# Bias and edge-count terms of the GRU update moved from the matmul to VectorE, with the update pipeline reordered across DVE, Pool and PE

A Trainium2 kernel in raw Bass, reviewed for correctness before it was run.

## The reference

~~~python
import numpy as np
import jax
import jax.numpy as jnp
def _softmax(x, axis=-1):
    return jax.nn.softmax(x, axis=axis)
def _gelu(x):
    return jax.nn.gelu(x, approximate=True)
def _silu(x):
    return jax.nn.silu(x)
def _sigmoid(x):
    return jax.nn.sigmoid(x)
def _layernorm(x, axis=-1, eps=1e-05):
    m = jnp.mean(x, axis=axis, keepdims=True)
    v = jnp.var(x, axis=axis, keepdims=True)
    return (x - m) / jnp.sqrt(v + eps)
def _scatter_add(tgt, idx, src, axis=0):
    return tgt.at[idx].add(src)
def _segment_sum(src, seg, n):
    return jax.ops.segment_sum(src, seg, n)
kernel_name = 'mk_gnn_preln_d1_gnn_r32_331491'
def setup_inputs(seed: int=0):
    np.random.seed(seed)
    _w = jnp.asarray
    def _rec_inputs():
        import jax
        import jax.numpy as jnp
        _gk = jax.random.key(seed)
        x = -8.776e-05 + 1 * jax.random.normal(jax.random.fold_in(_gk, 1), (3125, 256), jnp.float32)
        src = jax.random.randint(jax.random.fold_in(_gk, 2), (50000,), 0, 3125, jnp.int32)
        dst = jnp.minimum((3125 * jax.random.uniform(jax.random.fold_in(_gk, 3), (50000,)) ** 2.0).astype(jnp.int32), 99999)
        _o = jnp.argsort(dst, stable=True)
        src = src[_o]
        dst = dst[_o]
        edge_attr_64 = 0.000279952 + 1.00013 * jax.random.normal(jax.random.fold_in(_gk, 11), (50000, 64), jnp.float32)
        return (x, src, dst, edge_attr_64)
    x, src, dst, edge_attr_64 = _rec_inputs()
    def _L0_gnn_setup():
        import jax, jax.numpy as jnp
        import numpy as np
        N, E, H, ED = (625, 10000, 256, 64)
        key = jax.random.key(seed)
        ks = jax.random.split(key, 12)
        def init_w(k, shape, fan_in):
            return (jax.random.normal(k, shape, jnp.float32) / np.sqrt(fan_in)).astype(jnp.float32)
        h = jax.random.normal(ks[0], (N, H), jnp.float32)
        edge_indices = jax.random.randint(ks[1], (2, E), 0, N, jnp.int32)
        edge_attr = jax.random.normal(ks[2], (E, ED), jnp.float32)
        din = 2 * H + ED
        W1 = init_w(ks[3], (H, din), din)
        b1 = jnp.zeros((H,), jnp.float32)
        W2 = init_w(ks[4], (H, H), H)
        b2 = jnp.zeros((H,), jnp.float32)
        W_ih = init_w(ks[5], (3 * H, H), H)
        b_ih = jnp.zeros((3 * H,), jnp.float32)
        W_hh = init_w(ks[6], (3 * H, H), H)
        b_hh = jnp.zeros((3 * H,), jnp.float32)
        return {'h': h, 'edge_indices': edge_indices, 'edge_attr': edge_attr, 'W1': W1, 'b1': b1, 'W2': W2, 'b2': b2, 'W_ih': W_ih, 'b_ih': b_ih, 'W_hh': W_hh, 'b_hh': b_hh}
    _L0_gnn_all = _L0_gnn_setup()
    _L0_gnn_in = {k: v for k, v in _L0_gnn_all.items() if k in ('W1', 'b1', 'W2', 'b2', 'W_ih', 'b_ih', 'W_hh', 'b_hh')}
    del _L0_gnn_all
    return {'x': x, 'src': src, 'dst': dst, 'edge_attr_64': edge_attr_64, 'L0_gnn_W1': _L0_gnn_in['W1'], 'L0_gnn_b1': _L0_gnn_in['b1'], 'L0_gnn_W2': _L0_gnn_in['W2'], 'L0_gnn_b2': _L0_gnn_in['b2'], 'L0_gnn_W_ih': _L0_gnn_in['W_ih'], 'L0_gnn_b_ih': _L0_gnn_in['b_ih'], 'L0_gnn_W_hh': _L0_gnn_in['W_hh'], 'L0_gnn_b_hh': _L0_gnn_in['b_hh']}
def reference(x, src, dst, edge_attr_64, L0_gnn_W1, L0_gnn_b1, L0_gnn_W2, L0_gnn_b2, L0_gnn_W_ih, L0_gnn_b_ih, L0_gnn_W_hh, L0_gnn_b_hh):
    import jax
    import jax.numpy as jnp
    def _L0_gnn_ref(h, edge_indices, edge_attr, W1, b1, W2, b2, W_ih, b_ih, W_hh, b_hh):
        import jax, jax.numpy as jnp
        import numpy as np
        N, E, H, ED = (625, 10000, 256, 64)
        row, col = (edge_indices[0], edge_indices[1])
        edge_in = jnp.concatenate([h[row], h[col], edge_attr], axis=-1)
        msg = jax.nn.relu(edge_in @ W1.T + b1) @ W2.T + b2
        agg = jax.ops.segment_sum(msg, row, num_segments=h.shape[0])
        gx = agg @ W_ih.T + b_ih
        gh = h @ W_hh.T + b_hh
        xr, xz, xn = jnp.split(gx, 3, axis=-1)
        hr, hz, hn = jnp.split(gh, 3, axis=-1)
        r = jax.nn.sigmoid(xr + hr)
        z = jax.nn.sigmoid(xz + hz)
        n = jnp.tanh(xn + r * hn)
        h_new = (1.0 - z) * n + z * h
        return h_new
    edge_index = jnp.stack([src, dst])
    h = jnp.maximum(_layernorm(x, axis=-1), 0.0)
    x = x + _L0_gnn_ref(h, edge_index, edge_attr_64, L0_gnn_W1, L0_gnn_b1, L0_gnn_W2, L0_gnn_b2, L0_gnn_W_ih, L0_gnn_b_ih, L0_gnn_W_hh, L0_gnn_b_hh)
    return x
_drawn_inputs = setup_inputs
def setup_inputs(seed=0):
    import zlib
    import numpy as np
    out = dict(_drawn_inputs(seed))
    spreads = {'L0_gnn_b1': (0.0, 0.1),
     'L0_gnn_b2': (0.0, 0.1),
     'L0_gnn_b_ih': (0.0, 0.537),
     'L0_gnn_b_hh': (0.0, 0.655)}
    factors = {}
    for name, (base, spread) in spreads.items():
        noise = np.random.default_rng([zlib.crc32(name.encode()), seed]).standard_normal(out[name].shape)
        drawn = base * np.exp(spread * noise) if base else spread * noise
        out[name] = jnp.asarray(drawn.astype(out[name].dtype))
    for name, factor in factors.items():
        out[name] = (out[name] * factor).astype(out[name].dtype)
    return out
~~~

## The kernel before

This version passed the check below.

Parts that the change does not touch are left out, as marked.

~~~python
import concourse.bass as bass
from concourse import mybir
from contextlib import ExitStack
F32 = mybir.dt.float32
F32R = mybir.dt.float32r
BF16 = mybir.dt.bfloat16
I32 = mybir.dt.int32
ALU = mybir.AluOpType
ACT = mybir.ActivationFunctionType
P = 128
NODES, EDGES, H, ED = 3125, 50000, 256, 64
G3 = 3 * H
NB = -(-NODES // P)
NODES_PAD = NB * P
EC = -(-EDGES // P)
EDGES_PAD = EC * P
BINS = NB + 1
CH = 16
FULL = EC // CH
CH_LAST = EC - FULL * CH
UN = 32
NT = -(-((EDGES + NB * (P - 1)) // P) // UN) * UN
SLOTS = NT * P
TA = 3
OA = 7
GRP = 4
NG = 16
NGRP = NG // GRP
ROW = 2 * ED + 2
SW = H + 1
CX = 6
GW = G3 + H
EPS = 1e-5
UB = 6
BY_SP, BY_ACT = 9, 9
assert FULL == NB - 1 and FULL % 2 == 0 and NB % UB == 1 and UN % NG == 0
def gnn_layer(nc, x, src, dst, ea, w1pq, w1c, w2, wih, whh, b1, b2, bih, bhh, out):
    ctx = ExitStack()
    with ctx:
        def sb(name, shape, dt=F32):
            return ctx.enter_context(nc.sbuf_tensor(name, shape, dt))
        def sem(name):
            return ctx.enter_context(nc.semaphore(name))
        sorted_rows = nc.dram_tensor("sorted_rows", [SLOTS + P, ROW], F32, kind="Internal").ap()
        q_table = nc.dram_tensor("q_table", [NODES_PAD, H], F32, kind="Internal").ap()
        spill = nc.dram_tensor("spill", [NODES_PAD, GW], F32, kind="Internal").ap()
        ident = sb("ident", [P, P])
        ones = sb("ones", [P, P])
        below = sb("below", [P, P])
        zeros = sb("zeros", [P, SW])
        empty_row = sb("empty_row", [P, ROW])
        iota_i = sb("iota_i", [P, NT], I32)
        iota_f = sb("iota_f", [P, NT])
        eps_t = sb("eps_t", [P, 1])
        w1c_s = sb("w1c_s", [P, H])
        w1c_hi = sb("w1c_hi", [P, H], F32R)
        w1c_lo = sb("w1c_lo", [P, H], F32R)
        wih_s = sb("wih_s", [P, 2, G3])
        wc_s = sb("wc_s", [P, 2, G3])
        cb_s = sb("cb_s", [CX, G3], F32R)
        b1_s = sb("b1_s", [P, H])
        bhh_s = sb("bhh_s", [P, G3])
        b2_s = sb("b2_s", [P, 2])
        room = sb("room", [P, 4608])
        w1pq_s = room[:, 0:1024].rearrange("p (c n) -> p c n", c=2)
        whh_s = room[:, 1024:2560].rearrange("p (c n) -> p c n", c=2)
        w2_s = room[:, 3584:4096].rearrange("p (c n) -> p c n", c=2)
        g_tmp = room[:, 2560:2560 + 2 * GW].rearrange("p (r n) -> p r n", r=2)
        g_in = room[:, 0:3 * GW].rearrange("p (r n) -> p r n", r=3)
        x_in = room[:, 3072:3072 + 3 * H].rearrange("p (r n) -> p r n", r=3)
        src_i = sb("src_i", [P, EC], I32)
# ... lines 72 to 103 left out
        q_tmp = sb("q_tmp", [P, H])
        slot_i = sb("slot_i", [P, 2, CH], I32)
        oh = sb("oh", [P, 8, P], F32R)
        srt = sb("srt", [P, NGRP, GRP * ROW])
        ident_r = sb("ident_r", [P, P], F32R)
        tT = sb("tT", [P, 4, 2 * P], F32R)
        cnt_x = sb("cnt_x", [P, NB, CX])
        arena = sb("arena", [P, 9280])
        def cut(at, *dims):
            n = 1
            for d in dims:
                n *= d
            names = " ".join("abc"[:len(dims)])
            v = arena[:, at:at + n]
            return v if len(dims) == 1 else v.rearrange(
                f"p ({names}) -> p {names}", **{c: d for c, d in zip("abc", dims)})
        rows = cut(0, 2, CH, ROW)
        ea_in = cut(4160, 2, CH, ED)
        cwb = cut(6208, 4, G3)
        gath = cut(0, NG, H)
        m_t = cut(6208, 4, SW)
        pre = cut(7240, 4, H)
        s_in = cut(0, 3, H + CX)
        sT = cut(786, 3, H)
        rz = cut(1554, 3, 2 * H)
        nn = cut(3090, 3, H)
        upd = cut(3858, 3, H)
        o_t = cut(4626, 3, H)
        cT = sb("cT", [CX, 3, P], F32R)
        bih_s = sb("bih_s", [1, G3])
        cw_s = sb("cw_s", [1, G3])
        bank = [ctx.enter_context(nc.psum_tensor(f"bank{i}", [P, 512], F32)) for i in range(8)]
        ps_tr, ps_pre, ps_seg = bank[0:2], bank[2:6], bank[6:8]
        ps_rz, ps_n = bank[2:5], bank[5:8]
        src_in, dst_in, x_loaded = sem("src_in"), sem("dst_in"), sem("x_loaded")
        w_loaded = sem("w_loaded")
        empty_made, last_tiles = sem("empty_made"), sem("last_tiles")
# ... lines 141 to 144 left out
        pool_waited = sem("pool_waited")
        counted, summed = sem("counted"), sem("summed")
        place_step, slots_ready = sem("place_step"), sem("slots_ready")
        var_ready, std_ready, norm_ready = sem("var_ready"), sem("std_ready"), sem("norm_ready")
        wc_psum, wc_ready = sem("wc_psum"), sem("wc_ready")
        w1c_ready = sem("w1c_ready")
        cb_cut, cb_moved = sem("cb_cut"), sem("cb_moved")
        ea_loaded = [sem(f"ea_loaded{r}") for r in range(2)]
        hi_built, rows_built = sem("hi_built"), sem("rows_built")
        scattered = [sem(f"scattered{r}") for r in range(2)]
        h_ready, hT_psum, hT_ready = sem("h_ready"), sem("hT_psum"), sem("hT_ready")
        pq_psum, gh_psum = sem("pq_psum"), sem("gh_psum")
        p_ready, p_hi, p_done = sem("p_ready"), sem("p_hi"), sem("p_done")
# ... lines 158 to 165 left out
        gathered = [sem(f"gathered{g}") for g in range(NG)]
        oh_ready, tr_psum, tT_ready = sem("oh_ready"), sem("tr_psum"), sem("tT_ready")
        pre_psum, pre_ready, m_ready = sem("pre_psum"), sem("pre_ready"), sem("m_ready")
        seg_psum, s_added = sem("seg_psum"), sem("s_added")
        xu_loaded = [sem(f"xu_loaded{r}") for r in range(3)]
        gu_loaded = [sem(f"gu_loaded{r}") for r in range(3)]
        cnt_ready = sem("cnt_ready")
        s_copied, sT_psum, sT_ready = sem("s_copied"), sem("sT_psum"), sem("sT_ready")
        rz_psum, gx_psum, rz_sum, rz_ready = sem("rz_psum"), sem("gx_psum"), sem("rz_sum"), sem("rz_ready")
        rn_ready, n_sum, n_ready = sem("rn_ready"), sem("n_sum"), sem("n_ready")
        hn_ready, zd_ready, nx_ready = sem("hn_ready"), sem("zd_ready"), sem("nx_ready")
        o_ready = sem("o_ready")
        o_stored = [sem(f"o_stored{r}") for r in range(3)]
        block = ctx.enter_context(nc.Block())
        SCAT = 16 * CH
# ... lines 181 to 186 left out
        N_W = 11
        def loads_of(turn, j):
            return turn * (16 * UN // NG) + 16 * (j // NG + 1)
        def is_int(v, low):
            return isinstance(v, int) and v < low
        @block.sync
        def _(sp):
# ... lines 194 to 209 left out
            sp.wait_ge(pool_cleared, 16 * (NB - BY_SP - BY_ACT))
            sp.dma_start(xs_b[:, :, 0:H], x_v).then_inc(x_loaded, 16)
            for tile_, view in (
                (w1pq_s[:, :, :], w1pq.rearrange("(c p) n -> p c n", p=P)),
                (w1c_s[0:ED, :], w1c), (w1c_s[ED:2 * ED, :], w1c),
                (w2_s[:, :, :], w2.rearrange("(c p) n -> p c n", p=P)),
                (wih_s[:, :, :], wih.rearrange("(c p) n -> p c n", p=P)),
                (whh_s[:, :, :], whh.rearrange("(c p) n -> p c n", p=P)),
                (b1_s[:, :], b1.rearrange("(a n) -> a n", a=1).to_broadcast([P, H])),
                (bhh_s[:, :], bhh.rearrange("(a n) -> a n", a=1).to_broadcast([P, G3])),
                (b2_s[:, 0:1], b2[0:P].rearrange("(p a) -> p a", a=1)),
                (b2_s[:, 1:2], b2[P:2 * P].rearrange("(p a) -> p a", a=1)),
                (bih_s[0:1, :], bih.rearrange("(a n) -> a n", a=1)),
            ):
                sp.dma_start(tile_, view).then_inc(w_loaded, 16)
            def load_edges(k, r, loaded):
                sp.wait_ge(rows_built, loaded)
                sp.dma_start(ea_in[:, r, :, :], ea_v[:, bass.ds(k * CH, CH), :]).then_inc(ea_loaded[r], 16)
            for k in (2, 3):
                load_edges(k, k % 2, k - 1)
            sp.wait_ge(cb_cut, 1)
            for row, part in enumerate((0, 1, 0, 1, 2, 3)):
                sp.dma_start(cb_s[row:row + 1, :].bitcast(F32), cwb[0:1, part, :]).then_inc(cb_moved, 16)
            with sp.Fori(2, FULL // 2) as it:
                for r in range(2):
                    load_edges(2 * it + r, r, 2 * it + r - 1)
            sp.wait_ge(rows_built, FULL - 1)
            sp.dma_start(ea_in[:, 0, 0:CH_LAST, :], ea_v[:, FULL * CH:EC, :]).then_inc(ea_loaded[0], 16)
            sp.wait_ge(scattered[0], SCAT * (FULL // 2) + 16 * CH_LAST)
            sp.wait_ge(scattered[1], SCAT * (FULL // 2))
            def load_group(turn, g):
                sp.dma_start(srt[:, g, :].rearrange("p (t c) -> p t c", t=GRP),
                             sorted_v[:, bass.ds(turn * NG + g * GRP, GRP), :]).then_inc(srt_loaded[g], 16)
            def load_x(b, r):
                sp.dma_start(x_in[:, r, :], x_v[:, bass.ds(b, 1), :].rearrange("p b f -> p (b f)")
                             ).then_inc(xu_loaded[r], 16)
            def load_gates(b, r):
                sp.dma_start(g_in[:, r, :], spill_v[:, bass.ds(b, 1), :].rearrange("p b f -> p (b f)")
                             ).then_inc(gu_loaded[r], 16)
            for g in range(NGRP):
                load_group(0, g)
# ... lines 251 to 260 left out
            def serve_block(b, j, last):
                if not last:
                    sp.wait_ge(hn_ready, b + 1)
                    load_gates(b + 3, j % 3)
                sp.wait_ge(o_ready, b + 1)
                sp.dma_start(out_v[:, bass.ds(b, 1), :].rearrange("p b f -> p (b f)"), o_t[:, j % 3, :]
                             ).then_inc(o_stored[j % 3], 16)
# ... lines 268 to 277 left out
        def _(pool):
            pool.memset(empty_row[:, :], 0.0).then_inc(pool_step, 1)
            pool.memset(ident[:, :], 0.0).then_inc(pool_step, 1)
            pool.memset(ones[:, :], 1.0).then_inc(pool_step, 1)
            pool.memset(eps_t[:, :], EPS)
            pool.memset(bin_f[:, EC:(FULL + 1) * CH], 0.0)
            pool.memset(zeros[:, :], 0.0)
            pool.memset(cnt_x[:, :, 4:CX], 1.0)
            pool.wait_ge(pool_step, 3)
            pool.memset(empty_row[:, 2 * ED:2 * ED + 1], -1.0).then_inc(empty_made, 2)
            pool.affine_select(out=ident[:, :], in_=ident[:, :], compare_op=ALU.not_equal, fill=1.0, base=0,
                               pattern=[[-1, P]], channel_multiplier=1)
            pool.affine_select(out=below[:, :], in_=ones[:, :], compare_op=ALU.is_gt, fill=0.0, base=0,
                               pattern=[[1, P]], channel_multiplier=-1)
            pool.iota(part_i[:, :], pattern=[[1, 1]], base=0, channel_multiplier=1)
            pool.iota(iota_i[:, :], pattern=[[1, NT]], base=0, channel_multiplier=0).then_inc(consts_ready, 1)
            def scatter(r, n):
                for c in range(n):
                    pool.indirect_dma_start(
                        out=sorted_rows, out_offset=bass.IndirectOffsetOnAxis(ap=slot_i[:, r, c:c + 1], axis=0),
                        in_=rows[:, r, c, :], in_offset=None).then_inc(scattered[r], 16)
            pool.wait_ge(clear_ready, 1)
            pool.wait_ge(spare_cleared, 16)
            for b in range(BY_SP + BY_ACT, NB):
                pool.indirect_dma_start(
                    out=sorted_rows, out_offset=bass.IndirectOffsetOnAxis(ap=clear_i[:, b:b + 1], axis=0),
                    in_=empty_row[:, :], in_offset=None).then_inc(pool_cleared, 16)
            pool.wait_ge(slots_cleared, 16 * (BY_SP + BY_ACT))
            pool.wait_ge(pool_cleared, 16 * (NB - BY_SP - BY_ACT))
            with pool.Fori(0, FULL // 2) as it:
                for r in range(2):
                    pool.wait_ge(rows_built, 2 * it + (r + 1))
                    pool.sem_inc(pool_waited, 1)
                    scatter(r, CH)
            pool.wait_ge(rows_built, FULL + 1)
            scatter(0, CH_LAST)
            pool.wait_ge(cb_moved, 16 * CX)
            pool.memset(m_t[:, :, H:SW], 1.0).then_inc(m_init, 1)
            pool.wait_ge(q_stored, 16 * NB)
            def gather(turn, j):
                slot = j % NG
                g = slot // GRP
                if slot % GRP == 0:
                    pool.wait_ge(srt_loaded[g], loads_of(turn, j))
                    if not isinstance(turn, int):
                        pool.sem_inc(pool_waited, 1)
                at = (slot % GRP) * ROW + ROW - 1
                pool.indirect_dma_start(
                    out=gath[:, slot, :], out_offset=None, in_=q_table,
                    in_offset=bass.IndirectOffsetOnAxis(ap=srt[:, g, at:at + 1].bitcast(I32), axis=0),
                ).then_inc(gathered[slot], 16)
            for j in range(UN):
                gather(0, j)
            with pool.Fori(1, NT // UN) as turn:
                for j in range(UN):
                    gather(turn, j)
            def finish(b, j, stored, loads):
                r = j % 3
                pool.wait_ge(n_ready, b + 1)
                pool.wait_ge(xu_loaded[r], loads)
                if stored is not None:
                    pool.wait_ge(o_stored[r], stored)
                pool.tensor_tensor(o_t[:, r, :], nn[:, r, :], x_in[:, r, :], ALU.add).then_inc(nx_ready, 1)
                pool.wait_ge(zd_ready, b + 1)
                pool.wait_ge(nx_ready, b + 1)
                pool.tensor_tensor(o_t[:, r, :], o_t[:, r, :], upd[:, r, :], ALU.add).then_inc(o_ready, 1)
            def update_step(turn, j):
                b = turn * UB + j
                stored = turn * (16 * UB // 3) + 16 * (j // 3)
                finish(b, j, None if isinstance(stored, int) and stored == 0 else stored, stored + 16)
            for j in range(UB):
                update_step(0, j)
# ... lines 350 to 355 left out
        def _(dve):
            n_step = [0]
            def link(ins):
                n_step[0] += 1
                ins.then_inc(dve_step, 1)
                dve.wait_ge(dve_step, n_step[0])
            V = nc.vector
            dve.wait_ge(src_in, 16)
            link(V.tensor_scalar(tmp_i[:, :], src_i[:, :], 7, None, ALU.arith_shift_right))
            V.tensor_copy(bin_b[:, :], tmp_i[:, :])
            link(V.tensor_copy(bin_f[:, 0:EC], tmp_i[:, :]))
            for b in range(BINS):
                if b >= 2:
                    dve.wait_ge(counted, b - 1)
                V.tensor_scalar(junk[:, b % 2, :], bin_b[:, :], float(b), None, ALU.is_equal, ALU.add,
                                accum_out=counts[:, b:b + 1]).then_inc(counted, 1)
            link(V.tensor_scalar(tmp_i[:, :], src_i[:, :], P - 1, None, ALU.bitwise_and))
            dve.wait_ge(consts_ready, 1)
            V.tensor_copy(iota_f[:, :], iota_i[:, :])
            V.tensor_copy(part_f[:, :], part_i[:, :])
            V.tensor_copy(ident_r[:, :], ident[:, :]).then_inc(ident_ready, 1)
            link(V.tensor_copy(loc_f[:, :], tmp_i[:, :]))
            dve.wait_ge(summed, 1)
            link(V.tensor_scalar(tiles_i[:, :], bank[0][:, 0:BINS], float(P - 1), None, ALU.add))
            link(V.tensor_scalar(tiles_i[:, :], tiles_i[:, :], 7, None, ALU.arith_shift_right))
            link(V.tensor_copy(tiles_f[:, :], tiles_i[:, :]))
            link(V.tensor_tensor_scan(tiles_end[:, :], ones[:, 0:BINS], tiles_f[:, :], 0.0, ALU.mult, ALU.add))
            V.tensor_scalar(last_tile[:, :], tiles_end[:, 0:NB], -1.0, 0.0, ALU.add, ALU.max).then_inc(last_tiles, 1)
            dve.wait_ge(last_tiles, 1)
            V.tensor_scalar(clear_i[:, :], last_tile[:, :], float(P), part_f[:, :], ALU.mult, ALU.add
                            ).then_inc(clear_ready, 1)
            link(V.tensor_tensor(tile_start[:, :], tiles_end[:, :], tiles_f[:, :], ALU.subtract))
            V.memset(tile_start[:, NB:BINS], float(NT)).then_inc(start_ready, 1)
            dve.wait_ge(start_ready, 1)
# ... lines 390 to 392 left out
            def place(k, r, n, place_no):
# ... lines 394 to 408 left out
                V.tensor_reduce(slot_f[:, r, 0:n], in_bin[:, :, 0:n].rearrange("p b c -> p c b"),
                                mybir.AxisListType.X, ALU.add).then_inc(slots_ready, 1)
            def build(k, r, n, turn):
                if turn is not None:
# ... lines 413 to 419 left out
                V.tensor_tensor(rows[:, r, 0:n, ED:2 * ED], ea_in[:, r, 0:n, :], rows[:, r, 0:n, 0:ED],
                                ALU.subtract).then_inc(rows_built, 1)
            def node_block(b, r, first):
                dve.wait_ge(pq_psum, b + 1)
                if not first:
                    dve.wait_ge(p_done, b)
                V.tensor_tensor(p_tmp[:, :], bank[1][:, 0:H], b1_s[:, :], ALU.add).then_inc(p_ready, 1)
                V.tensor_copy(xs[:, bass.ds(b * SW, SW)], zeros[:, :])
                dve.wait_ge(gh_psum, b + 1)
                V.tensor_tensor(g_tmp[:, r, 0:512], bank[2][:, :], bhh_s[:, 0:512], ALU.add)
                V.tensor_tensor(g_tmp[:, r, 512:G3], bank[3][:, 0:256], bhh_s[:, 512:G3], ALU.add).then_inc(gh_ready, 1)
                dve.wait_ge(p_hi, b + 1)
                hi = p_tab[:, bass.ds(b * (2 * H), H)]
                V.tensor_tensor(p_tab[:, bass.ds(b * (2 * H) + H, H)], p_tmp[:, :], hi.bitcast(F32),
                                ALU.subtract).then_inc(p_done, 1)
            place(0, 0, CH, 0)
            build(0, 0, CH, None)
# ... lines 437 to 440 left out
            for b in range(NB):
                last = V.bn_stats(stats[:, b, :], xs_b[:, b, 0:H])
            link(last)
            for b in range(NB):
                last = V.bn_aggr(mv[:, b, :], stats[:, b:b + 1, :])
            last.then_inc(var_ready, 1)
            dve.wait_ge(w_loaded, 16 * N_W)
            link(V.tensor_copy(w1c_hi[:, :], w1c_s[:, :]))
            V.tensor_tensor(w1c_lo[:, :], w1c_s[:, :], w1c_hi[:, :].bitcast(F32), ALU.subtract).then_inc(w1c_ready, 1)
            dve.wait_ge(std_ready, 1)
            link(V.reciprocal(rstd[:, :], rstd[:, :]))
            V.scalar_tensor_tensor(out=nmr[:, :], in0=mv[:, :, 0], scalar=-1.0, in1=rstd[:, :],
                                   op0=ALU.mult, op1=ALU.mult).then_inc(norm_ready, 1)
            build(2, 0, CH, 1)
            place(3, 1, CH, 3)
            for c in range(2):
                dve.wait_ge(wc_psum, c + 1)
                V.tensor_copy(wc_s[:, c, 0:512], bank[1 + 2 * c][:, :])
                V.tensor_copy(wc_s[:, c, 512:G3], bank[2 + 2 * c][:, 0:256])
            dve.wait_ge(wc_psum, 3)
            V.tensor_copy(cw_s[:, 0:512], bank[5][0:1, :])
            V.tensor_copy(cw_s[:, 512:G3], bank[6][0:1, 0:256]).then_inc(wc_ready, 1)
            dve.wait_ge(wc_ready, 1)
            for n, whole in ((0, cw_s), (2, bih_s)):
                last = V.tensor_copy(cwb[0:1, n, :].bitcast(F32R), whole[:, :])
            link(last)
            for n, whole in ((0, cw_s), (2, bih_s)):
                last = V.tensor_tensor(cwb[0:1, n + 1, :], whole[:, :], cwb[0:1, n, :], ALU.subtract)
            last.then_inc(cb_cut, 1)
            dve.wait_ge(col_psum, 1)
            link(V.tensor_copy(start_col[:, :], bank[7][0:NB, 0:1]))
            V.tensor_scalar(started[:, :], iota_f[0:NB, :], start_col[:, :], None, ALU.is_ge).then_inc(started_ready, 1)
            build(3, 1, CH, 1)
            place(4, 0, CH, 4)
            node_block(0, 0, True)
            dve.wait_ge(blk_psum, 1)
            V.tensor_scalar(off_p[:, :], bank[7][0:1, 0:NT], -1.0, float(2 * H), ALU.add, ALU.mult)
            V.tensor_scalar(off_s[:, :], bank[7][0:1, 0:NT], -1.0, float(SW), ALU.add, ALU.mult).then_inc(tabs_ready, 1)
            for k in (4, 5):
                build(k, k % 2, CH, 2)
# ... lines 481 to 505 left out
            def add_sums(turn, j, off):
# ... lines 507 to 510 left out
                s = xs[:, bass.ds(off, SW)]
                V.tensor_tensor(s, s, ps_seg[j % 2][:, 0:SW], ALU.add).then_inc(s_added, 1)
            def offsets(turn, eng_type, tab, top):
                _, vals = nc.values_load_multi_w_load_instructions(
# ... lines 515 to 531 left out
            dve.wait_ge(p_done, NB)
            turn_of(0, True, False)
            with dve.Fori(1, NT // UN - 1) as turn:
                turn_of(turn, False, False)
            turn_of(NT // UN - 1, False, True)
            dve.wait_ge(s_added, NT)
            cnt = xs_b[:, :, H]
            for n in range(2):
                last = V.tensor_copy(cnt_x[:, :, n].bitcast(F32R), cnt)
            link(last)
            for n in range(2):
                last = V.tensor_tensor(cnt_x[:, :, 2 + n], cnt, cnt_x[:, :, n], ALU.subtract)
            last.then_inc(cnt_ready, 1)
            def update_step(turn, j):
                b = turn * UB + j
                r, q = j % 3, (j - 1) % 3
                here = not (isinstance(b, int) and b >= NB)
                before = not (isinstance(b, int) and b < 1)
                if here:
                    dve.wait_ge(rz_psum, b + 1)
                    dve.wait_ge(gu_loaded[r], turn * (16 * UB // 3) + 16 * (j // 3 + 1))
                    V.tensor_tensor(rz[:, r, :], ps_rz[r][:, :], g_in[:, r, 0:512], ALU.add).then_inc(rz_sum, 1)
                if before:
                    dve.wait_ge(n_ready, b)
                    V.tensor_tensor(upd[:, q, :], g_in[:, q, G3:GW], nn[:, q, :], ALU.subtract).then_inc(hn_ready, 1)
                    dve.wait_ge(hn_ready, b)
                    V.tensor_tensor(upd[:, q, :], upd[:, q, :], rz[:, q, H:2 * H], ALU.mult).then_inc(zd_ready, 1)
                if here:
                    dve.wait_ge(rz_ready, b + 1)
                    if not is_int(b, 3):
                        dve.wait_ge(o_ready, b - 2)
                    V.tensor_tensor(nn[:, r, :], rz[:, r, 0:H], g_in[:, r, 512:G3], ALU.mult).then_inc(rn_ready, 1)
                    dve.wait_ge(rn_ready, b + 1)
                    dve.wait_ge(gx_psum, b + 1)
                    V.tensor_tensor(nn[:, r, :], nn[:, r, :], ps_n[r][:, 0:H], ALU.add).then_inc(n_sum, 1)
            for j in range(UB):
                update_step(0, j)
            with dve.Fori(1, NB // UB - 1) as turn:
                for j in range(UB):
                    update_step(turn, j)
            for j in range(UB + 2):
                update_step(NB // UB - 1, j)
        @block.scalar
        def _(act):
            A = nc.scalar
# ... lines 577 to 582 left out
            def normalize(b, r, stored):
                if stored is not None:
                    act.wait_ge(g_stored[r], stored)
                A.activation(g_tmp[:, r, G3:GW], xs[:, bass.ds(b * SW, H)], ACT.Relu, bias=nmr[:, bass.ds(b, 1)],
                             scale=rstd[:, bass.ds(b, 1)]).then_inc(h_ready, 1)
            def node_block(b, r, pair, first=False, last=False):
                act.wait_ge(hT_psum, b + 1)
                A.activation(hT[:, :, :], bank[0][:, 0:2 * P].rearrange("p (a b) -> p a b", a=2), ACT.Copy
# ... lines 591 to 594 left out
                if not first:
                    act.wait_ge(q_stored, 16 * b)
                A.activation(q_tmp[:, :], bank[4][:, 0:H], ACT.Copy).then_inc(q_ready, 1)
                act.wait_ge(p_ready, b + 1)
                A.activation(p_tab[:, bass.ds(b * (2 * H), H)], p_tmp[:, :], ACT.Copy).then_inc(p_hi, 1)
                act.wait_ge(q_ready, b + 1)
                act.dma_start(q_v[:, bass.ds(b, 1), :].rearrange("p b f -> p (b f)"), q_tmp[:, :]
# ... lines 602 to 636 left out
            def copy_transposed(turn, j):
                act.wait_ge(tr_psum, turn * UN + (j + 1))
                A.activation(tT[:, j % 4, :], ps_tr[j % 2][:, 0:2 * P], ACT.Copy).then_inc(tT_ready, 1)
            def relu(turn, j):
                t = turn * UN + j
                act.wait_ge(pre_ready, t + 1)
                A.activation(m_t[:, j % 4, 0:H], pre[:, j % 4, :], ACT.Relu).then_inc(m_ready, 1)
            def turn_of(turn, first, last):
# ... lines 645 to 649 left out
                for j in range(UN):
                    if not last or j + TA + 1 < UN:
                        copy_transposed(turn + (j + TA + 1) // UN, (j + TA + 1) % UN)
                    if not last or j + TA < UN:
                        relu(turn + (j + TA) // UN, (j + TA) % UN)
            turn_of(0, True, False)
            with act.Fori(1, NT // UN - 1) as turn:
                turn_of(turn, False, False)
            turn_of(NT // UN - 1, False, True)
            act.wait_ge(s_added, NT)
            def copy_sums(b, j):
                if not is_int(b, 3):
                    act.wait_ge(sT_psum, b - 2)
                A.activation(s_in[:, j % 3, 0:H], xs[:, bass.ds(b * SW, H)], ACT.Copy)
                if isinstance(b, int) and b == 0:
                    act.wait_ge(cnt_ready, 1)
                A.activation(s_in[:, j % 3, H:H + CX], cnt_x[:, bass.ds(b, 1), :].rearrange("p b c -> p (b c)"),
                             ACT.Copy).then_inc(s_copied, 1)
            def sums_T(b, j):
                act.wait_ge(sT_psum, b + 1)
                if not is_int(b, 3):
                    act.wait_ge(gx_psum, b - 2)
                A.activation(sT[:, j % 3, :], bank[j % 2][:, 0:2 * P], ACT.Copy)
                A.activation(cT[:, j % 3, :], bank[j % 2][0:CX, 2 * P:3 * P], ACT.Copy).then_inc(sT_ready, 1)
            def sigmoid(b, j):
                act.wait_ge(rz_sum, b + 1)
                A.activation(rz[:, j % 3, :], rz[:, j % 3, :], ACT.Sigmoid).then_inc(rz_ready, 1)
            def tanh(b, j):
                act.wait_ge(n_sum, b + 1)
                A.activation(nn[:, j % 3, :], nn[:, j % 3, :], ACT.Tanh).then_inc(n_ready, 1)
            def update_step(turn, j):
                b = turn * UB + j
                sigmoid(b, j)
                if not (isinstance(b, int) and b + 3 >= NB):
                    sums_T(b + 3, j + 3)
                if not (isinstance(b, int) and b + 5 >= NB):
# ... lines 686 to 700 left out
        def _(pe):
            T = nc.tensor
            pe.wait_ge(consts_ready, 1)
            pe.wait_ge(counted, BINS)
            T.matmul(bank[0][:, 0:BINS], ones[:, :], counts[:, :], start=True, stop=True)
            T.matmul(bank[0][:, 64:64 + BINS], below[:, :], counts[:, :], start=True, stop=True).then_inc(summed, 1)
            pe.wait_ge(start_ready, 1)
            T.matmul(bank[7][0:NB, 0:1], tile_start[0:1, 0:NB], ones[0:1, 0:1], start=True, stop=True
                     ).then_inc(col_psum, 1)
            pe.wait_ge(w_loaded, 16 * N_W)
            for k in range(2):
                for lo, n, bk in ((0, 512, bank[1 + 2 * k]), (512, 256, bank[2 + 2 * k])):
                    for c in range(2):
                        last = T.matmul(bk[:, 0:n], w2_s[:, c, k * P:(k + 1) * P], wih_s[:, c, lo:lo + n],
                                        start=(c == 0), stop=(c == 1))
                last.then_inc(wc_psum, 1)
            for lo, n, bk in ((0, 512, bank[5]), (512, 256, bank[6])):
                for c in range(2):
                    last = T.matmul(bk[0:1, 0:n], b2_s[:, c:c + 1], wih_s[:, c, lo:lo + n],
                                    start=(c == 0), stop=(c == 1))
            last.then_inc(wc_psum, 1)
            pe.wait_ge(wc_ready, 1)
            pe.wait_ge(started_ready, 1)
            T.matmul(bank[7][0:1, 0:NT], ones[0:NB, 0:1], started[:, :], start=True, stop=True).then_inc(blk_psum, 1)
            def node_block(b1_, r, first):
                pe.wait_ge(h_ready, b1_)
                for c in range(2):
                    last = T.transpose(bank[0][:, c * P:(c + 1) * P], g_tmp[:, r, G3 + c * P:G3 + (c + 1) * P], ident[:, :])
                last.then_inc(hT_psum, 1)
                pe.wait_ge(hT_ready, b1_)
                if not first:
                    pe.wait_ge(q_ready, b1_ - 1)
                    pe.wait_ge(p_ready, b1_ - 1)
                for lo, bk in ((0, bank[1]), (H, bank[4])):
                    for c in range(2):
# ... lines 736 to 738 left out
                if not first:
                    pe.wait_ge(gh_ready, b1_ - 1)
                for lo, n, bk in ((0, 512, bank[2]), (512, 256, bank[3])):
                    for c in range(2):
# ... lines 743 to 746 left out
            with pe.Fori(1, NB // 2 + 1) as pair:
                for r in range(2):
                    node_block(2 * pair + r, 1 - r, False)
            pe.wait_ge(tabs_ready, 1)
            pe.wait_ge(ident_ready, 1)
            pe.wait_ge(p_done, NB)
            pe.wait_ge(gh_ready, NB)
            pe.wait_ge(w1c_ready, 1)
            def transposes(turn, j):
                t = turn * UN + j
                pe.wait_ge(oh_ready, t + 1)
                g, at = j % NG // GRP, (j % GRP) * ROW
                bk = ps_tr[j % 2]
                T.transpose(bk[:, 0:P].bitcast(F32R), srt[:, g, at:at + P].bitcast(F32R), ident_r[:, :])
                T.transpose(bk[:, P:2 * P].bitcast(F32R), oh[:, j % 8, :], ident_r[:, :]).then_inc(tr_psum, 1)
            def terms(turn, j, off):
                t = turn * UN + j
                pe.wait_ge(tT_ready, t + 1)
                acc = ps_pre[j % 4][:, 0:H]
                T.matmul(acc, tT[:, j % 4, 0:P], w1c_hi[:, :], start=True, stop=False)
# ... lines 767 to 770 left out
            def node_sums(turn, j):
                t = turn * UN + j
                pe.wait_ge(m_ready, t + 1)
                if not (isinstance(t, int) and t < 2):
                    pe.wait_ge(s_added, t - 1)
                T.matmul(ps_seg[j % 2][:, 0:SW], oh[:, j % 8, :].bitcast(F32), m_t[:, j % 4, :], start=True, stop=True
                         ).then_inc(seg_psum, 1)
# ... lines 778 to 784 left out
            def turn_of(turn, first, last):
# ... lines 786 to 794 left out
                for j in range(UN):
# ... lines 796 to 799 left out
                    node_sums(turn, j)
            turn_of(0, True, False)
            with pe.Fori(1, NT // UN - 1) as turn:
                turn_of(turn, False, False)
            turn_of(NT // UN - 1, False, True)
            pe.wait_ge(s_added, NT)
            pe.wait_ge(cb_moved, 16 * CX)
            def sums_T(b, j):
                pe.wait_ge(s_copied, b + 1)
                if not is_int(b, 2):
                    pe.wait_ge(sT_ready, b - 1)
                for c in range(2):
                    T.transpose(bank[j % 2][:, c * P:(c + 1) * P], s_in[:, j % 3, c * P:(c + 1) * P], ident[:, :])
                T.transpose(bank[j % 2][0:CX, 2 * P:3 * P], s_in[:, j % 3, H:H + CX], ident[:, :]).then_inc(sT_psum, 1)
            def products(b, j):
                pe.wait_ge(sT_ready, b + 1)
                if not is_int(b, 3):
                    pe.wait_ge(n_sum, b - 2)
                r = j % 3
                for lo, n, bk, made in ((0, 512, ps_rz[r], rz_psum), (512, 256, ps_n[r], gx_psum)):
                    for c in range(2):
                        T.matmul(bk[:, 0:n], sT[:, r, c * P:(c + 1) * P], wc_s[:, c, lo:lo + n],
                                 start=(c == 0), stop=False)
                    T.matmul(bk[:, 0:n], cT[:, r, :], cb_s[:, lo:lo + n], start=False, stop=True).then_inc(made, 1)
            def update_step(turn, j):
                b = turn * UB + j
                if not (isinstance(b, int) and b + 3 >= NB):
                    sums_T(b + 3, j + 3)
                if not (isinstance(b, int) and b + 1 >= NB):
                    products(b + 1, j + 1)
            for b in range(2):
# ... lines 831 to 840 left out
def kernel(x, src, dst, edge_attr_64, L0_gnn_W1, L0_gnn_b1, L0_gnn_W2, L0_gnn_b2, L0_gnn_W_ih, L0_gnn_b_ih,
# ... lines 842 to 862 left out
    args = [nc.dram_tensor(f"in_{k}", v.shape, mybir.dt.from_np(v.dtype), kind="ExternalInput").ap()
            for k, v in arrays.items()]
    out = nc.dram_tensor("out", (NODES_PAD, H), F32, kind="ExternalOutput").ap()
# ... lines 866 to 869 left out
~~~

## The change

The update phase used to transpose six extra columns per block and run two extra float32r matmuls so that PSUM already held the count-weighted message bias and the input bias. Now `b2 @ W_ih.T` is built on all 128 partitions in `cb_s` and added by `scalar_tensor_tensor` with the block's count column as scalar. The r and z parts of `bih` are folded into `bhh_s` before the node phase, and only the n part stays a K=2 matmul of `ones_r` and `bn_s`. PSUM banks are released earlier through `gx_read`, and the `h - n` subtraction moves to Pool to unload DVE.

~~~diff
--- before.py
+++ after.py
@@ -27,9 +27,8 @@
 NG = 16
 NGRP = NG // GRP
 ROW = 2 * ED + 2
 SW = H + 1
-CX = 6
 GW = G3 + H
 EPS = 1e-5
 UB = 6
 BY_SP, BY_ACT = 9, 9
@@ -56,9 +55,11 @@
         w1c_hi = sb("w1c_hi", [P, H], F32R)
         w1c_lo = sb("w1c_lo", [P, H], F32R)
         wih_s = sb("wih_s", [P, 2, G3])
         wc_s = sb("wc_s", [P, 2, G3])
-        cb_s = sb("cb_s", [CX, G3], F32R)
+        cb_s = sb("cb_s", [P, G3])
+        bn_s = sb("bn_s", [2, H], F32R)
+        ones_r = sb("ones_r", [2, P], F32R)
         b1_s = sb("b1_s", [P, H])
         bhh_s = sb("bhh_s", [P, G3])
         b2_s = sb("b2_s", [P, 2])
         room = sb("room", [P, 4608])
@@ -106,9 +107,8 @@
         oh = sb("oh", [P, 8, P], F32R)
         srt = sb("srt", [P, NGRP, GRP * ROW])
         ident_r = sb("ident_r", [P, P], F32R)
         tT = sb("tT", [P, 4, 2 * P], F32R)
-        cnt_x = sb("cnt_x", [P, NB, CX])
         arena = sb("arena", [P, 9280])
         def cut(at, *dims):
             n = 1
             for d in dims:
@@ -118,21 +118,20 @@
             return v if len(dims) == 1 else v.rearrange(
                 f"p ({names}) -> p {names}", **{c: d for c, d in zip("abc", dims)})
         rows = cut(0, 2, CH, ROW)
         ea_in = cut(4160, 2, CH, ED)
-        cwb = cut(6208, 4, G3)
+        bn_cut = cut(6208, 2, H)
+        b2_wide = cut(6720, 2, P)
         gath = cut(0, NG, H)
         m_t = cut(6208, 4, SW)
         pre = cut(7240, 4, H)
-        s_in = cut(0, 3, H + CX)
-        sT = cut(786, 3, H)
-        rz = cut(1554, 3, 2 * H)
-        nn = cut(3090, 3, H)
-        upd = cut(3858, 3, H)
-        o_t = cut(4626, 3, H)
-        cT = sb("cT", [CX, 3, P], F32R)
-        bih_s = sb("bih_s", [1, G3])
-        cw_s = sb("cw_s", [1, G3])
+        s_in = cut(0, 3, H)
+        sT = cut(768, 3, H)
+        rz = cut(1536, 3, 2 * H)
+        nn = cut(3072, 3, H)
+        upd = cut(3840, 3, H)
+        o_t = cut(4608, 3, H)
+        bih_s = sb("bih_s", [P, G3])
         bank = [ctx.enter_context(nc.psum_tensor(f"bank{i}", [P, 512], F32)) for i in range(8)]
         ps_tr, ps_pre, ps_seg = bank[0:2], bank[2:6], bank[6:8]
         ps_rz, ps_n = bank[2:5], bank[5:8]
         src_in, dst_in, x_loaded = sem("src_in"), sem("dst_in"), sem("x_loaded")
@@ -147,9 +146,9 @@
         place_step, slots_ready = sem("place_step"), sem("slots_ready")
         var_ready, std_ready, norm_ready = sem("var_ready"), sem("std_ready"), sem("norm_ready")
         wc_psum, wc_ready = sem("wc_psum"), sem("wc_ready")
         w1c_ready = sem("w1c_ready")
-        cb_cut, cb_moved = sem("cb_cut"), sem("cb_moved")
+        b2_ready, bn_cut_ready, bn_moved = sem("b2_ready"), sem("bn_cut_ready"), sem("bn_moved")
         ea_loaded = [sem(f"ea_loaded{r}") for r in range(2)]
         hi_built, rows_built = sem("hi_built"), sem("rows_built")
         scattered = [sem(f"scattered{r}") for r in range(2)]
         h_ready, hT_psum, hT_ready = sem("h_ready"), sem("hT_psum"), sem("hT_ready")
@@ -168,10 +167,10 @@
         pre_psum, pre_ready, m_ready = sem("pre_psum"), sem("pre_ready"), sem("m_ready")
         seg_psum, s_added = sem("seg_psum"), sem("s_added")
         xu_loaded = [sem(f"xu_loaded{r}") for r in range(3)]
         gu_loaded = [sem(f"gu_loaded{r}") for r in range(3)]
-        cnt_ready = sem("cnt_ready")
         s_copied, sT_psum, sT_ready = sem("s_copied"), sem("sT_psum"), sem("sT_ready")
+        gx_read, rz_part = sem("gx_read"), sem("rz_part")
         rz_psum, gx_psum, rz_sum, rz_ready = sem("rz_psum"), sem("gx_psum"), sem("rz_sum"), sem("rz_ready")
         rn_ready, n_sum, n_ready = sem("rn_ready"), sem("n_sum"), sem("n_ready")
         hn_ready, zd_ready, nx_ready = sem("hn_ready"), sem("zd_ready"), sem("nx_ready")
         o_ready = sem("o_ready")
@@ -218,19 +217,19 @@
                 (b1_s[:, :], b1.rearrange("(a n) -> a n", a=1).to_broadcast([P, H])),
                 (bhh_s[:, :], bhh.rearrange("(a n) -> a n", a=1).to_broadcast([P, G3])),
                 (b2_s[:, 0:1], b2[0:P].rearrange("(p a) -> p a", a=1)),
                 (b2_s[:, 1:2], b2[P:2 * P].rearrange("(p a) -> p a", a=1)),
-                (bih_s[0:1, :], bih.rearrange("(a n) -> a n", a=1)),
+                (bih_s[:, :], bih.rearrange("(a n) -> a n", a=1).to_broadcast([P, G3])),
             ):
                 sp.dma_start(tile_, view).then_inc(w_loaded, 16)
             def load_edges(k, r, loaded):
                 sp.wait_ge(rows_built, loaded)
                 sp.dma_start(ea_in[:, r, :, :], ea_v[:, bass.ds(k * CH, CH), :]).then_inc(ea_loaded[r], 16)
             for k in (2, 3):
                 load_edges(k, k % 2, k - 1)
-            sp.wait_ge(cb_cut, 1)
-            for row, part in enumerate((0, 1, 0, 1, 2, 3)):
-                sp.dma_start(cb_s[row:row + 1, :].bitcast(F32), cwb[0:1, part, :]).then_inc(cb_moved, 16)
+            sp.wait_ge(bn_cut_ready, 1)
+            for part in range(2):
+                sp.dma_start(bn_s[part:part + 1, :].bitcast(F32), bn_cut[0:1, part, :]).then_inc(bn_moved, 16)
             with sp.Fori(2, FULL // 2) as it:
                 for r in range(2):
                     load_edges(2 * it + r, r, 2 * it + r - 1)
             sp.wait_ge(rows_built, FULL - 1)
@@ -281,9 +280,8 @@
             pool.memset(ones[:, :], 1.0).then_inc(pool_step, 1)
             pool.memset(eps_t[:, :], EPS)
             pool.memset(bin_f[:, EC:(FULL + 1) * CH], 0.0)
             pool.memset(zeros[:, :], 0.0)
-            pool.memset(cnt_x[:, :, 4:CX], 1.0)
             pool.wait_ge(pool_step, 3)
             pool.memset(empty_row[:, 2 * ED:2 * ED + 1], -1.0).then_inc(empty_made, 2)
             pool.affine_select(out=ident[:, :], in_=ident[:, :], compare_op=ALU.not_equal, fill=1.0, base=0,
                                pattern=[[-1, P]], channel_multiplier=1)
@@ -310,9 +308,9 @@
                     pool.sem_inc(pool_waited, 1)
                     scatter(r, CH)
             pool.wait_ge(rows_built, FULL + 1)
             scatter(0, CH_LAST)
-            pool.wait_ge(cb_moved, 16 * CX)
+            pool.wait_ge(bn_moved, 32)
             pool.memset(m_t[:, :, H:SW], 1.0).then_inc(m_init, 1)
             pool.wait_ge(q_stored, 16 * NB)
             def gather(turn, j):
                 slot = j % NG
@@ -333,8 +331,9 @@
                     gather(turn, j)
             def finish(b, j, stored, loads):
                 r = j % 3
                 pool.wait_ge(n_ready, b + 1)
+                pool.tensor_tensor(upd[:, r, :], g_in[:, r, G3:GW], nn[:, r, :], ALU.subtract).then_inc(hn_ready, 1)
                 pool.wait_ge(xu_loaded[r], loads)
                 if stored is not None:
                     pool.wait_ge(o_stored[r], stored)
                 pool.tensor_tensor(o_t[:, r, :], nn[:, r, :], x_in[:, r, :], ALU.add).then_inc(nx_ready, 1)
@@ -372,8 +371,9 @@
             link(V.tensor_scalar(tmp_i[:, :], src_i[:, :], P - 1, None, ALU.bitwise_and))
             dve.wait_ge(consts_ready, 1)
             V.tensor_copy(iota_f[:, :], iota_i[:, :])
             V.tensor_copy(part_f[:, :], part_i[:, :])
+            V.tensor_copy(ones_r[:, :], ones[0:2, :])
             V.tensor_copy(ident_r[:, :], ident[:, :]).then_inc(ident_ready, 1)
             link(V.tensor_copy(loc_f[:, :], tmp_i[:, :]))
             dve.wait_ge(summed, 1)
             link(V.tensor_scalar(tiles_i[:, :], bank[0][:, 0:BINS], float(P - 1), None, ALU.add))
@@ -444,8 +444,9 @@
             for b in range(NB):
                 last = V.bn_aggr(mv[:, b, :], stats[:, b:b + 1, :])
             last.then_inc(var_ready, 1)
             dve.wait_ge(w_loaded, 16 * N_W)
+            V.tensor_copy(b2_wide[:, :, :], b2_s[:, :].unsqueeze(2).to_broadcast([P, 2, P])).then_inc(b2_ready, 1)
             link(V.tensor_copy(w1c_hi[:, :], w1c_s[:, :]))
             V.tensor_tensor(w1c_lo[:, :], w1c_s[:, :], w1c_hi[:, :].bitcast(F32), ALU.subtract).then_inc(w1c_ready, 1)
             dve.wait_ge(std_ready, 1)
             link(V.reciprocal(rstd[:, :], rstd[:, :]))
@@ -457,17 +458,14 @@
                 dve.wait_ge(wc_psum, c + 1)
                 V.tensor_copy(wc_s[:, c, 0:512], bank[1 + 2 * c][:, :])
                 V.tensor_copy(wc_s[:, c, 512:G3], bank[2 + 2 * c][:, 0:256])
             dve.wait_ge(wc_psum, 3)
-            V.tensor_copy(cw_s[:, 0:512], bank[5][0:1, :])
-            V.tensor_copy(cw_s[:, 512:G3], bank[6][0:1, 0:256]).then_inc(wc_ready, 1)
-            dve.wait_ge(wc_ready, 1)
-            for n, whole in ((0, cw_s), (2, bih_s)):
-                last = V.tensor_copy(cwb[0:1, n, :].bitcast(F32R), whole[:, :])
-            link(last)
-            for n, whole in ((0, cw_s), (2, bih_s)):
-                last = V.tensor_tensor(cwb[0:1, n + 1, :], whole[:, :], cwb[0:1, n, :], ALU.subtract)
-            last.then_inc(cb_cut, 1)
+            V.tensor_copy(cb_s[:, 0:512], bank[5][:, :])
+            V.tensor_copy(cb_s[:, 512:G3], bank[6][:, 0:256]).then_inc(wc_ready, 1)
+            V.tensor_copy(bn_cut[0:1, 0, :].bitcast(F32R), bih_s[0:1, 512:G3])
+            link(V.tensor_tensor(bhh_s[:, 0:512], bhh_s[:, 0:512], bih_s[:, 0:512], ALU.add))
+            V.tensor_tensor(bn_cut[0:1, 1, :], bih_s[0:1, 512:G3], bn_cut[0:1, 0, :], ALU.subtract
+                            ).then_inc(bn_cut_ready, 1)
             dve.wait_ge(col_psum, 1)
             link(V.tensor_copy(start_col[:, :], bank[7][0:NB, 0:1]))
             V.tensor_scalar(started[:, :], iota_f[0:NB, :], start_col[:, :], None, ALU.is_ge).then_inc(started_ready, 1)
             build(3, 1, CH, 1)
@@ -534,37 +532,34 @@
             with dve.Fori(1, NT // UN - 1) as turn:
                 turn_of(turn, False, False)
             turn_of(NT // UN - 1, False, True)
             dve.wait_ge(s_added, NT)
-            cnt = xs_b[:, :, H]
-            for n in range(2):
-                last = V.tensor_copy(cnt_x[:, :, n].bitcast(F32R), cnt)
-            link(last)
-            for n in range(2):
-                last = V.tensor_tensor(cnt_x[:, :, 2 + n], cnt, cnt_x[:, :, n], ALU.subtract)
-            last.then_inc(cnt_ready, 1)
             def update_step(turn, j):
                 b = turn * UB + j
                 r, q = j % 3, (j - 1) % 3
                 here = not (isinstance(b, int) and b >= NB)
                 before = not (isinstance(b, int) and b < 1)
                 if here:
+                    count = xs[:, bass.ds(b * SW + H, 1)]
+                    if not is_int(b, 3):
+                        dve.wait_ge(o_ready, b - 2)
                     dve.wait_ge(rz_psum, b + 1)
-                    dve.wait_ge(gu_loaded[r], turn * (16 * UB // 3) + 16 * (j // 3 + 1))
-                    V.tensor_tensor(rz[:, r, :], ps_rz[r][:, :], g_in[:, r, 0:512], ALU.add).then_inc(rz_sum, 1)
+                    V.scalar_tensor_tensor(out=rz[:, r, :], in0=cb_s[:, 0:512], scalar=count, in1=ps_rz[r][:, :],
+                                           op0=ALU.mult, op1=ALU.add).then_inc(rz_part, 1)
                 if before:
-                    dve.wait_ge(n_ready, b)
-                    V.tensor_tensor(upd[:, q, :], g_in[:, q, G3:GW], nn[:, q, :], ALU.subtract).then_inc(hn_ready, 1)
                     dve.wait_ge(hn_ready, b)
                     V.tensor_tensor(upd[:, q, :], upd[:, q, :], rz[:, q, H:2 * H], ALU.mult).then_inc(zd_ready, 1)
                 if here:
+                    dve.wait_ge(gu_loaded[r], turn * (16 * UB // 3) + 16 * (j // 3 + 1))
+                    dve.wait_ge(rz_part, b + 1)
+                    V.tensor_tensor(rz[:, r, :], rz[:, r, :], g_in[:, r, 0:512], ALU.add).then_inc(rz_sum, 1)
+                    dve.wait_ge(gx_psum, b + 1)
+                    V.scalar_tensor_tensor(out=nn[:, r, :], in0=cb_s[:, 512:G3], scalar=count, in1=ps_n[r][:, 0:H],
+                                           op0=ALU.mult, op1=ALU.add).then_inc(gx_read, 1)
                     dve.wait_ge(rz_ready, b + 1)
-                    if not is_int(b, 3):
-                        dve.wait_ge(o_ready, b - 2)
-                    V.tensor_tensor(nn[:, r, :], rz[:, r, 0:H], g_in[:, r, 512:G3], ALU.mult).then_inc(rn_ready, 1)
+                    V.tensor_tensor(upd[:, r, :], rz[:, r, 0:H], g_in[:, r, 512:G3], ALU.mult).then_inc(rn_ready, 1)
                     dve.wait_ge(rn_ready, b + 1)
-                    dve.wait_ge(gx_psum, b + 1)
-                    V.tensor_tensor(nn[:, r, :], nn[:, r, :], ps_n[r][:, 0:H], ALU.add).then_inc(n_sum, 1)
+                    V.tensor_tensor(nn[:, r, :], nn[:, r, :], upd[:, r, :], ALU.add).then_inc(n_sum, 1)
             for j in range(UB):
                 update_step(0, j)
             with dve.Fori(1, NB // UB - 1) as turn:
                 for j in range(UB):
@@ -659,19 +654,14 @@
             act.wait_ge(s_added, NT)
             def copy_sums(b, j):
                 if not is_int(b, 3):
                     act.wait_ge(sT_psum, b - 2)
-                A.activation(s_in[:, j % 3, 0:H], xs[:, bass.ds(b * SW, H)], ACT.Copy)
-                if isinstance(b, int) and b == 0:
-                    act.wait_ge(cnt_ready, 1)
-                A.activation(s_in[:, j % 3, H:H + CX], cnt_x[:, bass.ds(b, 1), :].rearrange("p b c -> p (b c)"),
-                             ACT.Copy).then_inc(s_copied, 1)
+                A.activation(s_in[:, j % 3, :], xs[:, bass.ds(b * SW, H)], ACT.Copy).then_inc(s_copied, 1)
             def sums_T(b, j):
                 act.wait_ge(sT_psum, b + 1)
                 if not is_int(b, 3):
                     act.wait_ge(gx_psum, b - 2)
-                A.activation(sT[:, j % 3, :], bank[j % 2][:, 0:2 * P], ACT.Copy)
-                A.activation(cT[:, j % 3, :], bank[j % 2][0:CX, 2 * P:3 * P], ACT.Copy).then_inc(sT_ready, 1)
+                A.activation(sT[:, j % 3, :], bank[j % 2][:, 0:2 * P], ACT.Copy).then_inc(sT_ready, 1)
             def sigmoid(b, j):
                 act.wait_ge(rz_sum, b + 1)
                 A.activation(rz[:, j % 3, :], rz[:, j % 3, :], ACT.Sigmoid).then_inc(rz_ready, 1)
             def tanh(b, j):
@@ -713,11 +703,12 @@
                     for c in range(2):
                         last = T.matmul(bk[:, 0:n], w2_s[:, c, k * P:(k + 1) * P], wih_s[:, c, lo:lo + n],
                                         start=(c == 0), stop=(c == 1))
                 last.then_inc(wc_psum, 1)
+            pe.wait_ge(b2_ready, 1)
             for lo, n, bk in ((0, 512, bank[5]), (512, 256, bank[6])):
                 for c in range(2):
-                    last = T.matmul(bk[0:1, 0:n], b2_s[:, c:c + 1], wih_s[:, c, lo:lo + n],
+                    last = T.matmul(bk[:, 0:n], b2_wide[:, c, :], wih_s[:, c, lo:lo + n],
                                     start=(c == 0), stop=(c == 1))
             last.then_inc(wc_psum, 1)
             pe.wait_ge(wc_ready, 1)
             pe.wait_ge(started_ready, 1)
@@ -802,26 +793,30 @@
             with pe.Fori(1, NT // UN - 1) as turn:
                 turn_of(turn, False, False)
             turn_of(NT // UN - 1, False, True)
             pe.wait_ge(s_added, NT)
-            pe.wait_ge(cb_moved, 16 * CX)
+            pe.wait_ge(bn_moved, 32)
             def sums_T(b, j):
                 pe.wait_ge(s_copied, b + 1)
                 if not is_int(b, 2):
                     pe.wait_ge(sT_ready, b - 1)
                 for c in range(2):
-                    T.transpose(bank[j % 2][:, c * P:(c + 1) * P], s_in[:, j % 3, c * P:(c + 1) * P], ident[:, :])
-                T.transpose(bank[j % 2][0:CX, 2 * P:3 * P], s_in[:, j % 3, H:H + CX], ident[:, :]).then_inc(sT_psum, 1)
+                    last = T.transpose(bank[j % 2][:, c * P:(c + 1) * P], s_in[:, j % 3, c * P:(c + 1) * P],
+                                       ident[:, :])
+                last.then_inc(sT_psum, 1)
             def products(b, j):
                 pe.wait_ge(sT_ready, b + 1)
                 if not is_int(b, 3):
-                    pe.wait_ge(n_sum, b - 2)
+                    pe.wait_ge(gx_read, b - 2)
                 r = j % 3
-                for lo, n, bk, made in ((0, 512, ps_rz[r], rz_psum), (512, 256, ps_n[r], gx_psum)):
-                    for c in range(2):
-                        T.matmul(bk[:, 0:n], sT[:, r, c * P:(c + 1) * P], wc_s[:, c, lo:lo + n],
-                                 start=(c == 0), stop=False)
-                    T.matmul(bk[:, 0:n], cT[:, r, :], cb_s[:, lo:lo + n], start=False, stop=True).then_inc(made, 1)
+                for c in range(2):
+                    last = T.matmul(ps_rz[r][:, :], sT[:, r, c * P:(c + 1) * P], wc_s[:, c, 0:512],
+                                    start=(c == 0), stop=(c == 1))
+                last.then_inc(rz_psum, 1)
+                for c in range(2):
+                    T.matmul(ps_n[r][:, 0:H], sT[:, r, c * P:(c + 1) * P], wc_s[:, c, 512:G3],
+                             start=(c == 0), stop=False)
+                T.matmul(ps_n[r][:, 0:H], ones_r[:, :], bn_s[:, :], start=False, stop=True).then_inc(gx_psum, 1)
             def update_step(turn, j):
                 b = turn * UB + j
                 if not (isinstance(b, int) and b + 3 >= NB):
                     sums_T(b + 3, j + 3)
~~~

## The check

The check is the build for the chip, then a run in the instruction-level simulator with its race detector on. The run must end, and the outputs must be finite and agree with the reference within bounds. The ways it can end:

A. it passes
B. a data race: two accesses to the same memory (SBUF, PSUM or DRAM) that nothing orders, a PSUM bank conflict among them
C. a semaphore race: a wait that different increments can meet, or an increment or clear that is not ordered with a wait and can change what the wait sees
D. deadlock or hang: instructions wait on each other for ever, whether the build finds the cycle, the simulator stops, or the run times out
E. NaN or inf turns up in an output or on the way
F. wrong values: finite, but they differ from the reference by more than the check allows
G. a read of memory that was never written or still holds another tile's data, or an access out of bounds
H. the build refuses the kernel: no space, an operand or instruction that the hardware rules do not allow, or a check of the builder such as low-precision accumulation
I. the chip stops the program with an error

## The review, before the run

**Arena reuse, setup.** `bn_cut` is 6208..6720 and `b2_wide` is 6720..6976. Both lie past `ea_in`, which ends at 6208, and both lie under `m_t`.
- PE reads `b2_wide` after `pe.wait_ge(b2_ready, 1)` and then raises `wc_psum` to 3.
- DVE waits for that 3 before it raises `bn_cut_ready`, and SP's two copies follow.
- Pool's `m_t` memset stands behind `pool.wait_ge(bn_moved, 32)`, so both buffers are dead by then. Two copies of 16 make 32, and nobody waits for a partial value.
- ACT's writes to `m_t` come after gathers that Pool issues later still.

**DVE read-after-write in setup.** The hi half of `bn_cut` is written before `link(...)` on the `bhh_s` add. DVE completes in order, so the wait inside `link` covers the hi half, `cb_s` and `bhh_s`. `node_block(0, 0, True)` reads `bhh_s` only later. `ones_r` is written before the instruction that raises `ident_ready`, and PE waits for that.

**PSUM in the update.** `products(b)` rewrites `ps_rz[r]` and `ps_n[r]` after `pe.wait_ge(gx_read, b - 2)`, so block b-3 has passed `gx_read`. That increment follows the `ps_rz` read on the same engine, so both banks are free. The accumulation flags are right: the rz group stops at `c == 1`, and the n group stops at the `ones_r` matmul. Each `scalar_tensor_tensor` has one PSUM input.

**SBUF slots, depth 3.**
- `rz`, `nn` and `upd` of slot r are first written after `dve.wait_ge(o_ready, b - 2)`. Pool's last add for block b-3 raises that value, after every reader of the slot.
- `upd` now holds `r*hn`, then `h-n`, then `z*(h-n)`. DVE consumes the first before `n_sum`. Pool overwrites it after `n_ready`, and DVE multiplies after `hn_ready`. Pool reads the result after `zd_ready`.
- The `nn` write and the later `nn + upd` are separated by `dve.wait_ge(rn_ready, b + 1)`, raised by a later DVE instruction.
- Pool reads `g_in` without its own `gu_loaded` wait, but DVE waited for it. The chain `n_sum`, tanh, `n_ready` carries that order to Pool.
- SP reloads `g_in` on `hn_ready`, now raised by Pool. It implies the DVE reads too, because Pool waited on `n_ready`.

**Counts at the edges.** NB is 25 and the last DVE turn runs b = 18..25. At b = 24, j = 6, the `gu_loaded[0]` wait is 96 + 48 = 144, which is nine loads. At b = 25 only the `before` part runs, with q = 0 and `hn_ready` 25. Pool raises that semaphore once per block, 25 times.

**Deadlock.** This deserves the least trust. `rz_sum` of block b now follows the wait for `hn_ready` b, so sigmoid(b) depends on tanh(b-1). That is safe if ACT issues tanh(b-1) before sigmoid(b). The tail of ACT's `update_step` is left out, but it calls `sigmoid(b, j)` without a guard on b, and a tanh in the same step fits that. Pool reaches finish(b-1) after finish(b-2), which needs `zd_ready` b-1 from DVE step b-1. PE's products for block b need `sT_ready` of block b and `gx_read` of block b-3. No cycle appears.

**Numerics.** gx = S·Wc + count·(b2·W_ih) + b_ih. The rz part of `bih` enters once through `bhh_s` and the spill. The n part enters once through `bn_s`, outside the r product. The output n + x + z(h−n) matches the reference. The count column is cleared from `zeros` of width SW and summed from ones, and it is now multiplied in fp32.

**Build.** SBUF use falls: `cw_s`, `cT` and `cnt_x` go, while `bn_s` and `ones_r` are small. `cb_s` and `bih_s` keep their bytes per partition. Arena cuts of the update end at 5376. The count scalar at a register offset resembles `nmr[:, bass.ds(b, 1)]`, which ACT already uses. A small doubt remains about `unsqueeze(2)` and the extra loop offsets.

Chances: A 0.84, B 0.04, C 0.01, D 0.04, E 0.01, F 0.02, G 0.01, H 0.03, I 0.00.

Forecast: A

## The result

The version passed the check.

## Why

The run ended with no race and with values inside the bounds. No earlier try and no run with a part left out is shown, so the lines below explain the pass. Every slip named here is not run.

**PSUM release.** PE rewrites `ps_rz[r]` and `ps_n[r]` for block b after `pe.wait_ge(gx_read, b - 2)`. DVE raises `gx_read` on the instruction that reads `ps_n[r]`, after the one that reads `ps_rz[r]`, so both banks of block b-3 have been read. Waiting on `rz_part` instead would have freed `ps_n` before its read. ACT's `sums_T(b)` stands behind `sigmoid(b - 3)`, which needs only `rz_sum`, so nothing else visible would have held PE back.

**`upd` used three times.** In block b DVE writes r·hn and adds it into `nn`, raising `n_sum`. ACT's tanh raises `n_ready`, Pool writes h−n and raises `hn_ready`, and DVE multiplies by z and raises `zd_ready`. Pool then adds the result into `o_t`. Each rewrite waits for a semaphore that follows the last read. DVE's next use of the slot comes after `dve.wait_ge(o_ready, b - 2)`.

**`g_in` reload.** SP waits `hn_ready` b+1 before `load_gates(b + 3, j % 3)`. That increment moved to Pool's subtraction, the last of the slot's three reads. The two DVE reads come before `n_sum`, hence before `n_ready`, which Pool waited for. Releasing the slot on `rn_ready` would have let the load overwrite the h that Pool still needs.

**Counts.** DVE's `hn_ready` increment is gone and Pool's is its only replacement, once per block, 25 in all. SP makes two `bn_moved` copies, 32, and both waits ask for 32. At b = 24 the `gu_loaded[0]` wait is 96 + 48 = 144, the nine loads of blocks 0, 3, …, 24.

**Progress.** DVE step b waits for `hn_ready` b. Pool raises it in finish(b-1), after `n_ready` b and after finish(b-2), which needs `zd_ready` b-1 from DVE step b-1. ACT must issue tanh(b-1) before sigmoid(b). The end of ACT's step is left out, and the pass agrees with that order.

**Setup.** `bn_cut` and `b2_wide` end at 6976, under `m_t`, which spans 6208 to 7236. PE's reads come before `wc_psum` 3, then `bn_cut_ready`, SP's copies, and Pool's `pool.wait_ge(bn_moved, 32)` ahead of its memset. The `bhh_s` add is linked before `node_block(0, 0, True)`. Placed after it, block 0 would have spilled gates without `bih`.

**Algebra.** The r and z parts of `bih` may join `bhh_s`, because those gates add gx and gh before the sigmoid. The n part may not, because r multiplies hn, so it stays with gx through `ones_r` and `bn_s`. Folding all 768 columns would have given wrong values. `cb_s` holds b2·W_ih on every partition and is scaled by that partition's count in fp32.

**Space.** `cw_s`, `cT` and `cnt_x` free 3072 + 1536 + 600 bytes per partition. `bn_s` and `ones_r` take 1024 + 512.

The evidence does not settle how close the values came to the bound, or whether every wait is needed. The `o_ready` wait may be partly covered by Pool's program order behind `hn_ready`.

## On a chip

The Trainium skill's GPSIMD page gives a two-input fp32 `tensor_tensor` about twice VectorE's time, and its SBUF page says a VectorE op with two SBUF inputs contends with a GpSimd op that reads SBUF, so the subtraction moved to Pool may cost time that the pass says nothing about. Sigmoid and tanh on the chip come from table approximations (ScalarE page), and whether the chip's float32r rounding matches what the hi/lo cut of `bih` relies on was not shown.

## The review in hindsight

The forecast was right. What decided it was following each slot to its last reader on another engine. The `g_in` reload was closed by noting that Pool's `hn_ready` implies the DVE reads because "Pool waited on `n_ready`". The three lives of `upd` were each tied to a named semaphore.

The deadlock question was handled soundly. It followed the new dependency of sigmoid(b) on tanh(b-1), stated that the end of ACT's `update_step` was left out, and checked Pool and PE for a way back.

One argument leaves its ground unstated: "DVE completes in order, so the wait inside `link` covers the hi half". The hi copy carries no semaphore of its own, and the review took in-order completion as given. The pass agrees with it.

## What to carry to other kernels

When an operation moves to another engine and takes its semaphore along, list everyone who waits on that semaphore and check that the new increment still implies all the earlier reads and writes those waiters relied on. Here the chain through `n_sum` and `n_ready` kept that true.

When a bank is released earlier, check that the releasing increment follows every read of every bank the waiter will overwrite. When a bias is folded into another term, check whether a later multiplication separates the two.
